# Causal cross-attention followed by a top-2 mixture of eight experts

A Trainium2 kernel in raw Bass, and a series of changes to it. Each change is traced through the code, then its result is given.

The kernel drives each engine with its own instruction stream, and semaphores alone order the streams. Attention runs over `NG = 8` groups of four heads: the tensor engine writes scores, the scalar engine exponentiates them into `p0` and `p1`, the first 128 keys are masked in place, and `values` and `last_values` accumulate a pair of groups in the PSUM bank `av`. The tokens are then routed in two blocks of four tiles: `place` computes slots, the Pool engine scatters rows to DRAM with `send`, and `select_rows` writes selection matrices in SBUF for the experts that are gathered on chip. `gather_on_chip` and `gather_first` multiply rows by those selections into PSUM, with `sel_ready` and the table `SELECTED` telling the tensor engine which selection exists. The experts follow through `up`, `down` and `turn_results`, and their results are collected by indirect DMAs or by `pick_results`.

## The inputs

The reference program's inputs, by name, type and shape:

~~~text
x: float32 [2, 512, 128]
ctx_1024: float32 [2, 154, 128]
g_xattn: float32 [1]
g_ffn: float32 [1]
L0_xattn_Wq: float32 [128, 128]
L0_xattn_Wk: float32 [128, 128]
L0_xattn_Wv: float32 [128, 128]
L0_xattn_Wo: float32 [128, 128]
L0_ffn_Wr: float32 [128, 8]
L0_ffn_W1: float32 [8, 128, 512]
L0_ffn_b1: float32 [8, 512]
L0_ffn_W2: float32 [8, 512, 128]
L0_ffn_b2: float32 [8, 128]
~~~

## The kernel

This version passes the check below. Parts that the changes do not touch are left out, as marked.

~~~python
from contextlib import ExitStack
import concourse.bass as bass
from concourse import mybir
F32 = mybir.dt.float32
F32R = mybir.dt.float32r
BF16 = mybir.dt.bfloat16
F16 = mybir.dt.float16
U32 = mybir.dt.uint32
ALU = mybir.AluOpType
ACT = mybir.ActivationFunctionType
AX = mybir.AxisListType
P = 128
B, S, D = 2, 512, 128
C = 154
H, HD = 16, 8
T = B * S
NT = T // P
QT = S // P
C1 = C - P
CP = P + 32
Q1 = S - P
E, F = 8, 512
FC = F // P
TOPK = 2
CAP = max(1, int(T * 1.25 / E))
SLOTS = TOPK * CAP
ST = -(-SLOTS // P)
STORED = E - 2
PLACES = (E * SLOTS // P + 1) * P
LAST = SLOTS - (ST - 1) * P
ROW = 132
SCALE = float(HD) ** -0.5
NEG = -1e30
EPS = 1e-5
FAR = 8192.0
FINITE = 3e38
NG = 4 * B
VW = 32
ONES_AT = (2 * HD, HD + 1)
SPLIT_FIRST = 4
ON_CHIP = 2
PICKED = 3
PRODUCTS = ((0, 0), (0, 1), (1, 0))
# ... lines 44 to 47 left out
def build(nc, x, ctxT, gx, gf, wqT, wkT, wvT, woT, wr, w1, b1T, w2, b2T, out):
    with ExitStack() as stack:
        def sb(name, shape, dt=F32):
            return stack.enter_context(nc.sbuf_tensor(name, shape, dt))
        def psum(name, shape, dt=F32):
            return stack.enter_context(nc.psum_tensor(name, shape, dt))
        def sem(name):
            return stack.enter_context(nc.semaphore(name))
        slots = nc.dram_tensor("slots", (PLACES, ROW), F32, kind="Internal").ap()
        results = nc.dram_tensor("results", (TOPK * T, D), F32, kind="Internal").ap()
        X = sb("X", [P, NT, D])
        CT = sb("CT", [P, B, P + 4 * 32])
        WKQ = sb("WKQ", [P, 2 * D])
        WK, WQ = WKQ[:, 0:D], WKQ[:, D:2 * D]
        WV, WO = (sb(n, [P, D]) for n in ("WV", "WO"))
        WR = sb("WR", [P, E])
# ... lines 64 to 67 left out
        G = sb("G", [P, 2])
# ... lines 69 to 128 left out
        WOT = wo_wr[:, 0:D]
        WRC = wo_wr[:, D:D + E]
        WOR = sb("WOR", [P, E])
# ... lines 132 to 163 left out
        hT = late[:, 0:2 * FC * SLOTS].rearrange("p (t c s) -> p t c s", t=2, c=FC)
        hT_part = shared[:, 0:2 * 2 * FC * SLOTS].rearrange("p (t w c s) -> p t w c s", t=2, w=2, c=FC)
        w1_part = w1_all[:, :].rearrange("p (e w f) -> p e w f", e=E, w=2)
        w2_low = sb("w2_low", [P, SPLIT_FIRST, 2, FC, D], F32R)
        w2_high = q_pack_all[:, 0:(E - SPLIT_FIRST) * 2 * FC * D].rearrange(
            "p (e w c d) -> p e w c d", e=E - SPLIT_FIRST, w=2, c=FC)
        choice_rows = xn_all[:, :].rearrange("p (k n d) -> p k n d", k=TOPK, n=NT)
        token_row = W1[:, :, :].rearrange("p n f -> p (n f)")
        y_last = W2[:, :, :, :].rearrange("p n c d -> p (n c d)")[:, 0:2 * ST * D].rearrange(
            "p (e n d) -> p e n d", e=2, n=ST)
        sumT = late[:, 0:2 * QT * P].rearrange("p (h q) -> p h q", h=2)
        fin = X
        def pick(e, n):
            return w1_all[:, 2 * F * n:2 * F * n + T] if e == STORED else w2_low[:, n].rearrange("p w c d -> p (w c d)")
        y_part = [pick(e, ST)[:, 0:2 * ST * D].rearrange("p (w n d) -> p w n d", w=2, n=ST)
                  for e in range(STORED, E)]
        SELECTED = {(0, 0): 1, (1, 0): 2, (0, 1): 3, (1, 1): 5, (2, 0): 6, (2, 1): 7}
        def gathered(e):
            return ((sc1, av)[e] if e < ON_CHIP else turn[e % 2])[:, 0:SLOTS]
        def w1_whole(e):
            return W1[:, e % 2] if e < SPLIT_FIRST else w_late[:, e - SPLIT_FIRST, 0]
        def w2_whole(e):
            return W2[:, e % 2] if e < SPLIT_FIRST else w_late[:, e - SPLIT_FIRST, 1].rearrange(
                "p (c d) -> p c d", c=FC)
        def w2_part(e):
            return w2_low[:, e] if e < SPLIT_FIRST else w2_high[:, e - SPLIT_FIRST]
        y = p1[:, :, :].rearrange("p t (n d) -> p t n d", d=D)
        gelu_first = sb("gelu_first", [P, 1])
        yT = sb("yT", [P, 2, ST * P])
        result_of = sb("result_of", [P, E, ST], U32)
        sc = psum("sc", [P, 4, 512])
        sc1 = psum("sc1", [P, 512])
        av = psum("av", [P, 512])
        turn = [psum(f"turn{n}", [P, 512]) for n in range(2)]
        x_in = [sem(f"x_in{b}") for b in range(B)]
# ... lines 199 to 204 left out
        laid = sem("laid")
        vec_step = sem("vec_step")
        var_ready, rstd_ready, xn_ready = sem("var_ready"), sem("rstd_ready"), sem("xn_ready")
        kv_ps, kT_ready, v_ready = (sem(n) for n in ("kv_ps", "kT_ready", "v_ready"))
        minus_ready, k_packed_ps, k_packed = sem("minus_ready"), sem("k_packed_ps"), sem("k_packed")
        q_packed_ps, q_packed = sem("q_packed_ps"), sem("q_packed")
        kT_split, kTr_first, kTr_ready, k_ready = sem("kT_split"), sem("kTr_first"), sem("kTr_ready"), sem("k_ready")
        xnT_ps, xnT_ready, q_ps, q_high, q_ready = (
            sem(n) for n in ("xnT_ps", "xnT_ready", "q_ps", "q_high", "q_ready"))
        turn_full, turn_free = sem("turn_full"), sem("turn_free")
        pack_ready = sem("pack_ready")
        sc_full, sc_free, pv_done = sem("sc_full"), sem("sc_free"), sem("pv_done")
        masked, last_masked = sem("masked"), sem("last_masked")
        oT_ready = sem("oT_ready")
        w_high, w_split, w_late_split = sem("w_high"), sem("w_split"), sem("w_late_split")
        upto_cleared = sem("upto_cleared")
        cleared, zeroed = sem("cleared"), sem("zeroed")
        gate_ready = sem("gate_ready")
        rows_ready = sem("rows_ready")
        onehot_ready, slot_ready = sem("onehot_ready"), sem("slot_ready")
        centre_ready, router_ready, gated_ready = sem("centre_ready"), sem("router_ready"), sem("gated_ready")
        fold_ps, attn_ready, attnT_ps, attnT_ready = (
            sem(n) for n in ("fold_ps", "attn_ready", "attnT_ps", "attnT_ready"))
        x1_ps, x1_copied = sem("x1_ps"), sem("x1_copied")
        first_turned_ps, first_turned = sem("first_turned_ps"), sem("first_turned")
# ... lines 230 to 247 left out
        NPIECES = 4
        blocks = ((0, QT), (QT, NT))
        HALVES = ((QT, QT + 2), (QT + 2, NT))
        FIRST_TURNED, FIRST_PLACED = 5, 6
        ROUTER = {2: "weights", 3: 0, 4: 1}
# ... lines 253 to 256 left out
        FIRST_HEADS = 6
        def maxima_beside(g, n):
            todo = maxima_todo[sum(shares[:g + 1]):sum(shares[:g + 2])]
            cut = (0, 1, 2, 3, 4, 5, None) if g else (0, 1, 2, 4, 5, 6, None)
            return todo[cut[n]:cut[n + 1]]
        FOLD = (3, 5, 7)
# ... lines 263 to 274 left out
        FOLDED, TURNED = (sc[:, 3, :], sc1[:, :]), (sc[:, 0, :], av[:, :])
# ... lines 276 to 285 left out
        def _(sp):
# ... lines 287 to 304 left out
            for e in range(E):
                if 2 <= e < SPLIT_FIRST:
                    sp.wait_ge(w_split, e - 1)
                if e == SPLIT_FIRST:
                    sp.wait_ge(pv_done, NG - 1)
                if e == SPLIT_FIRST + 2:
                    sp.wait_ge(pv_done, NG)
                sp.dma_start(w1_whole(e), w1[e]).then_inc(w_in[e], 16)
                sp.dma_start(w2_whole(e), w2[e].rearrange("(c p) d -> p c d", p=P)).then_inc(w_in[e], 16)
            sp.wait_ge(sent, 16 * NT * TOPK)
            sp.wait_ge(xsT_ps, ON_CHIP)
            for e in (PICKED, *range(PICKED), *range(PICKED + 1, E)):
                r = slice(0, ROW) if e >= PICKED else slice(D, ROW)
# ... lines 318 to 329 left out
        def _(pool):
# ... lines 331 to 358 left out
            def root(tiles, n):
                pool.wait_ge(var_ready, n)
                nc.gpsimd.tensor_tensor(rstd[:, slice(*tiles)], mean_var[:, slice(*tiles), 1],
                                        half[:, slice(*tiles)], ALU.pow).then_inc(rstd_ready, 1)
# ... lines 363 to 426 left out
            def split_weights(n):
# ... lines 428 to 432 left out
                if n % 2:
                    last.then_inc(w_split, 1)
            def later_keys(g):
                pool.wait_ge(sc_free, 3 * g + 2)
                m = p0[:, g % 2, :, 0:P]
                pool.affine_select(out=m, in_=m, compare_op=ALU.is_ge, fill=0.0, base=0,
                                   pattern=[[0, 4], [1, P]], channel_multiplier=-1).then_inc(masked, 1)
            def send(k, t, choices=range(TOPK)):
                pool.wait_ge(slot_ready, k + 1)
                pool.wait_ge(ediff_ready, k + 1)
                pool.wait_ge(rows_ready, 1 if k == 0 else 2 + t - QT)
                for c in (TOPK * t + n for n in choices):
                    nc.gpsimd.indirect_dma_start(
                        out=slots, out_offset=bass.IndirectOffsetOnAxis(ap=slot_of[:, c:c + 1], axis=0),
                        in_=rows[:, t, :], in_offset=None,
                        bounds_check=E * SLOTS - 1, oob_is_err=False).then_inc(sent, 16)
            for g in range(NG - 1):
                if g == FIRST_PLACED:
                    root(blocks[0], 3)
                later_keys(g)
                if g < SPLIT_FIRST:
                    split_weights(2 * g)
                    split_weights(2 * g + 1)
                if g == SPLIT_FIRST:
                    pool.wait_ge(pool_step, steps[0])
                    pool.iota(token_row, pattern=[[1, NT], [NT, P]], base=0, channel_multiplier=0,
                              allow_small_or_imprecise_dtypes=True).then_inc(token_ready, 1)
            pool.wait_ge(laid, 16 * (1 + TOPK))
            pool.wait_ge(consts3, 2)
            for t in range(QT):
                send(0, t)
            root(blocks[1], 4)
            for t in range(QT, NT):
                send(1, t)
            for e in range(STORED):
                pool.wait_ge(index_ready, 1 if e <= ON_CHIP else 2)
                pool.wait_ge(y_ready, e + 1)
                for n in range(ST):
                    m = P if n < ST - 1 else LAST
                    nc.gpsimd.indirect_dma_start(
                        out=results, out_offset=bass.IndirectOffsetOnAxis(ap=result_of[0:m, e, n:n + 1], axis=0),
                        in_=y[0:m, e % 2, n, :], in_offset=None,
                        bounds_check=TOPK * T - 1, oob_is_err=False).then_inc(back[e % 2], 16)
        @block.scalar
        def _(act):
# ... lines 478 to 484 left out
            act.wait_ge(kv_ps, 1)
            act.activation(kT[:, :, :], sc1[:, 0:B * CP], ACT.Copy).then_inc(kT_ready, 1)
            def turned_rows(b):
                act.wait_ge(xnT_ps, b + 1)
                act.activation(xnT[:, b, :], sc[:, b, :], ACT.Copy).then_inc(xnT_ready, 1)
            def high_queries(b):
                act.wait_ge(q_ps, b + 1)
                act.activation(qT[:, 0, b, :], (sc[:, 2, :], sc1[:, :])[b], ACT.Copy).then_inc(q_high, 1)
            turned_rows(0)
            high_queries(0)
# ... lines 495 to 499 left out
            def place_values():
                act.wait_ge(kv_ps, 2)
                act.wait_ge(zeroed, 1)
                act.activation(v0[:, :, :, 0:HD],
                               av[:, 0:B * D].rearrange("p (b h d) -> p b h d", b=B, h=H),
                               ACT.Copy).then_inc(v_ready, 1)
                for j in range(4):
                    q = slice(32 * j, 32 * j + C1)
                    last_keys = av[q, B * D:2 * B * D].rearrange("p (b j i d) -> p b j i d", b=B, j=4, i=4)
                    act.activation(v1[q, :, :, j, 0:HD], last_keys[:, :, j], ACT.Copy).then_inc(v_ready, 1)
            turned_rows(1)
            place_values()
# ... lines 512 to 524 left out
            def copy_values(pair):
# ... lines 526 to 529 left out
                for n in range(pieces):
                    q = slice(S // pieces * n, S // pieces * (n + 1))
                    act.activation(oT[:, pair % 2, q], av[:, q], ACT.Copy).then_inc(oT_ready, 1)
            def exp_of_difference(k):
                tiles = slice(*blocks[k])
# ... lines 535 to 537 left out
            for g in range(NG):
# ... lines 539 to 546 left out
                act.wait_ge(sc_full, 3 * g + 3)
                act.activation(p1[:, t, :], sc1[:, 0:Q1], ACT.Exp, scale=SCALE).then_inc(sc_free, 1)
                if g == FIRST_TURNED:
                    act.wait_ge(first_turned_ps, 1)
                    act.activation(attnT, turn[turns.index(("turned", 0)) % 2][:, :], ACT.Copy).then_inc(first_turned, 1)
                if g == FIRST_PLACED:
                    exp_of_difference(0)
# ... lines 554 to 630 left out
            for h in range(2):
                act.wait_ge(sum_ps, h + 1)
                act.activation(sumT[:, h, :], turn[h][:, :], ACT.Copy).then_inc(sum_copied, 1)
        @block.tensor
        def _(pe):
            uses, full = [0], [0]
            occupied = [None, None]
            def bank(reader=None):
# ... lines 639 to 646 left out
                return turn[n]
            def fill(ps, n):
                for _ in range(n):
                    pe.matmul(ps, identb[:, :], mask_q[:, :, :].rearrange("p h k -> p (h k)"), start=True, stop=True,
                              skip_group_check=True)
# ... lines 652 to 657 left out
            pe.wait_ge(wk_in, 16)
            pe.matmul(sc1[:, 0:B * CP], WK[:, :], CT[:, :, 0:CP], start=True, stop=True).then_inc(kv_ps, 1)
            def queries(b):
                pe.wait_ge(xnT_ready, b + 1)
# ... lines 662 to 689 left out
            def maxima(todo):
                for b, qt, h0, nh, keys in todo:
                    ps = bank()
                    use_of["maxima", 4 * b + h0 // 4] = full[0]
                    if h0 % 4 + nh > 4:
                        use_of["maxima", 4 * b + h0 // 4 + 1] = full[0]
                    o = ps[:, 0:nh * keys].rearrange("p (h k) -> p h k", h=nh)
                    mm = pe.matmul(o, qT[:, 0, b, qt * P:qt * P + P], kTr[:, b, h0:h0 + nh, 0:keys],
                                   start=True, stop=(qt >= 2), skip_group_check=True)
                    if qt == 0:
                        mm = pe.matmul(o, identb[:, :], mask_q[:, 0:nh, :], start=False, stop=True,
                                       skip_group_check=True)
                    if qt == 1:
                        mm = pe.matmul(o[:, :, P:C], identb[:, :], mask_q[:, 0:nh, 0:C1], start=False,
                                       stop=True, skip_group_check=True)
                    mm.then_inc(turn_full, 1)
# ... lines 706 to 726 left out
            def last_scores(g):
                b, i = divmod(g, 4)
                if g:
                    pe.wait_ge(sc_free, 3 * g)
                pe.matmul(sc1[:, 0:Q1], k1[:, b, i].rearrange("p j k -> p (j k)"), q_pack[:, i, b, P:S],
                          start=True, stop=False, skip_group_check=True)
                pe.matmul(sc1[:, 0:32], identb[:, :], mask_k1[:, :], start=False, stop=True,
                          skip_group_check=True).then_inc(sc_full, 1)
            def values(g):
                b, i = divmod(g, 4)
                if g and g % 2 == 0:
                    pe.wait_ge(oT_ready, g // 2)
                pe.wait_ge(sc_free, 3 * g + 3)
                pe.wait_ge(*((masked, g + 1) if g < NG - 1 else (last_masked, 1)))
                for j in range(4):
                    at = VW * (4 * j + i) - HD * (i % 2)
                    pe.matmul(av[32 * j:32 * j + VW, :],
                              v0[:, b].rearrange("p h d -> p (h d)")[:, at:at + VW], p0[:, g % 2, j, :],
                              start=(g % 2 == 0), stop=False, skip_group_check=True)
            def last_values(g):
                b, i = divmod(g, 4)
                at = 4 * VW * i - HD * (i % 2)
                pe.matmul(av[:, P:S], v1[:, b].rearrange("p i j d -> p (i j d)")[:, at:at + 4 * VW], p1[:, g % 2, :],
                          start=False, stop=True, skip_group_check=True).then_inc(pv_done, 1)
            def fold_parts(pair):
                pe.wait_ge(oT_ready, pair + 1)
# ... lines 753 to 757 left out
            def turn_first():
                pe.wait_ge(turn_free, use_of["fold", 1])
                ps = bank((first_turned, 1))
                for t in range(QT):
                    mm = pe.transpose(ps[:, t * P:t * P + P], attn[:, t].rearrange("p n d -> p (n d)"), identf[:, :])
                mm.then_inc(first_turned_ps, 1)
            def project_first(h):
                pe.wait_ge(first_turned, 1)
                pe.wait_ge(gated_ready, 1)
                ps = bank()
                for c in range(2):
                    q = (2 * h + c) * P
                    mm = pe.matmul(ps[:, c * (D + E):(c + 1) * (D + E)], attnT[:, q:q + P], gated, start=(c == 0),
                                   stop=True, skip_group_check=True)
                mm.then_inc(turn_full, 1)
            def count(k):
                tiles = range(*blocks[k])
                here = range(len(tiles))
                pe.wait_ge(consts3, 2)
                ps = bank()
                w = TOPK * E
                behind = range(tiles[0])
                for u in behind:
                    pe.matmul(ps[:, 0:len(tiles) * w].rearrange("p (t c) -> p t c", c=w), ones[:, :],
                              onehot[:, u].rearrange("p k e -> p (k e)").unsqueeze(1)
                              .to_broadcast([P, len(tiles), w]), start=(u == 0), stop=False,
                              skip_group_check=True)
                pe.wait_ge(onehot_ready, k + 1)
                mm = pe.matmul(ps[:, 0:len(tiles) * w], upto[:, :],
                               onehot[:, slice(*blocks[k])].rearrange("p t k e -> p (t k e)"),
                               start=not behind, stop=False, skip_group_check=True)
                for c, u in zip(here, tiles[:-1]):
                    later = len(tiles) - 1 - c
                    mm = pe.matmul(ps[:, (c + 1) * w:len(tiles) * w].rearrange("p (t c) -> p t c", c=w),
                                   ones[:, :], onehot[:, u].rearrange("p k e -> p (k e)").unsqueeze(1)
                                   .to_broadcast([P, later, w]), start=False, stop=True,
                                   skip_group_check=True)
                mm.then_inc(turn_full, 1)
# ... lines 796 to 813 left out
            def pack(g):
                b, i = divmod(g, 4)
                ps = bank((q_packed, g + 1))
                pack_dims(b, i, ps[:, :])
                pe.wait_ge(turn_free, use_of["maxima", g])
                pack_maxima(i, ps).then_inc(q_packed_ps, 1)
            def project_values():
# ... lines 821 to 850 left out
            for g in range(NG + 1):
# ... lines 852 to 859 left out
                if g == 0:
                    pe.wait_ge(k_ready, 1)
                    pe.wait_ge(q_ready, 2)
                if g < NG:
                    last_scores(g)
                if g in FOLD:
                    fold_parts(FOLD.index(g))
                maxima(maxima_beside(g, 2))
                if g == 5:
                    fill(av[:, :], 3)
                if g == FIRST_TURNED:
                    turn_first()
                if g + 1 < NG:
                    pack(g + 1)
                maxima(maxima_beside(g, 3))
                if g == FIRST_TURNED:
                    for h in range(2):
                        project_first(h)
                if g == FIRST_PLACED:
                    count(0)
                if g == 1:
                    pe.wait_ge(v_ready, 5)
                if 1 <= g <= NG:
                    values(g - 1)
                maxima(maxima_beside(g, 4))
                if 1 <= g <= NG:
                    last_values(g - 1)
                maxima(maxima_beside(g, 5))
                if g == 3:
                    pe.wait_ge(k_ready, 2)
                if g in ROUTER:
                    router(ROUTER[g])
            def gather_on_chip(e, k):
                ps = gathered(e)
                pe.wait_ge(sel_ready, SELECTED[e, k])
                if k == 0:
                    pe.wait_ge(sc_free, 3 * NG)
                    pe.wait_ge(oT_ready, NG // 2 + 1)
                if e == ON_CHIP:
                    pe.wait_ge(turn_free, full[0])
                for part, ready in enumerate((rows_high, rows_split)):
                    for t in range(*blocks[k]):
                        pe.wait_ge(ready, 1 if k == 0 else 2 + (t - QT) // 2)
                        mm = pe.matmul(ps, rows_part[:, part, t, :], sel(e, t), start=(t == part == 0),
                                       stop=(t == NT - 1 and part == 1), skip_group_check=True)
                if k:
                    mm.then_inc(xsT_ps, 1)
            def gather_first():
                for first in range(QT, NT, 2):
                    pe.wait_ge(sel_ready, SELECTED[0, 1] + first // 2 - 2)
                    for part, ready in enumerate((rows_high, rows_split)):
                        pe.wait_ge(ready, first // 2)
# ... lines 912 to 922 left out
            def fold_half(h):
                pe.wait_ge(oT_ready, NG // 2 + h)
                for t in range(2 * h, 2 * h + 2):
                    mm = pe.transpose(FOLDED[h][:, t * P:t * P + P], oT[:, 1, t * P:t * P + P], identf[:, :])
# ... lines 927 to 933 left out
            def add_attention(h):
                pe.wait_ge(attnT_ready, h + 1)
                pe.wait_ge(gated_ready, 1)
                for c in range(2):
                    q = (2 * h + c) * P
                    mm = pe.matmul(sc[:, 1 + h, c * (D + E):(c + 1) * (D + E)], attnT[:, q:q + P], gated,
                                   start=False, stop=True, skip_group_check=True)
                mm.then_inc(x1_ps, 1)
            pe.wait_ge(sc_free, 3 * NG)
            add_rows(0)
            for h in range(2):
                fold_half(h)
            turn_attention(0)
            add_rows(1)
            turn_attention(1)
            for h in range(2):
                add_attention(h)
            gather_on_chip(0, 0)
            gather_on_chip(1, 0)
            fill(sc[:, 3, :], 4)
            count(1)
            fill(sc[:, 0, :], 8)
            def gather(e):
                ps = turn[e % 2]
                pe.wait_ge(xs_in[e], 16)
                if e < ON_CHIP + 2:
                    pe.wait_ge(turn_free, full[0])
                else:
                    pe.wait_ge(xsT_ready, e - 1)
                for n in range(ST):
                    m = P if n < ST - 1 else LAST
                    mm = pe.transpose(ps[:, n * P:n * P + m], xs[0:m, e, n, 0:D], identf[0:m, 0:m])
                mm.then_inc(xsT_ps, 1)
            def up(e, finished=None, then_gather=None):
                if e < SPLIT_FIRST:
                    pe.wait_ge(w_split, e + 1)
# ... lines 970 to 985 left out
            def down(e, chunks=range(FC)):
                ps = (sc1, av)[e % 2][:, 0:SLOTS]
                if e >= 2:
                    pe.wait_ge(y_ready, e - 1)
                for c in chunks:
                    if c % 2 == 0:
                        pe.wait_ge(h_split, 2 * e + c // 2 + 1)
                    for wp, hp in PRODUCTS:
                        mm = pe.matmul(ps, w2_part(e)[:, wp, c, :], hT_part[:, e % 2, hp, c, :],
                                       start=(c == 0 and wp == hp == 0), stop=(c == FC - 1 and wp == 1))
                if chunks[-1] == FC - 1:
                    mm.then_inc(yT_ps, 1)
            def turn_results(e):
                pe.wait_ge(yT_ready, e + 1)
                pe.wait_ge(padded, 1)
                for n in range(ST):
                    mm = pe.transpose((sc1, av)[e % 2][:, n * P:n * P + P], yT[:, e % 2, n * P:n * P + P],
                                      identf[:, :])
                mm.then_inc(y_ps, 1)
            gather_first()
            fill(sc[:, 3, :], 4)
            up(0)
            gather_on_chip(1, 1)
            down(0, range(FC // 2))
            up(1)
            down(0, range(FC // 2, FC))
            turn_results(0)
            gather_on_chip(2, 0)
            gather_on_chip(2, 1)
            down(1)
            for e in range(ON_CHIP, E):
                if ON_CHIP < e < E - 1:
                    gather(e + 1)
                up(e, 1 if e == ON_CHIP else e - 2 if e >= ON_CHIP + 2 else None, PICKED if e == ON_CHIP else None)
                if e > ON_CHIP:
                    down(e - 1)
            def pick_results(e, h):
                pe.wait_ge(y_split, e - STORED + 1)
                for n in range(ST):
                    pe.wait_ge(pick_ready, ST * (e - STORED) + n + 1)
                    for part in range(2):
                        mm = pe.matmul(turn[h][:, :], y_part[e - STORED][:, part, n, :],
                                       pick(e, n)[:, h * QT * P:(h + 1) * QT * P],
                                       start=(e == STORED and n == part == 0),
# ... lines 1030 to 1048 left out
        def _(dve):
# ... lines 1050 to 1061 left out
            def statistics(tiles, src):
                for t in range(*tiles):
                    last = dve.bn_stats(stats[:, t, :], src[:, t, :])
                step(last)
                for t in range(*tiles):
                    last = dve.bn_aggr(mean_var[:, t, :], stats[:, t, :])
                step(last)
                v = mean_var[:, slice(*tiles), 1]
                dve.tensor_scalar(v, v, EPS, None, ALU.add).then_inc(var_ready, 1)
            def layernorm(tiles, src, dst, ready):
                norms[0] += 1
                dve.wait_ge(rstd_ready, norms[0])
                for t in range(*tiles):
                    last = dve.tensor_scalar(dst[:, t, 0:D], src[:, t, :], mean_var[:, t, 0:1],
                                             rstd[:, t:t + 1], ALU.subtract, ALU.mult)
                last.then_inc(ready, 1)
            def maxima(todo):
                for b, qt, h0, nh, keys in todo:
                    ps = bank()
                    dve.tensor_reduce(top[:, qt, h0:h0 + nh, 3 * HD],
                                      ps[:, 0:nh * keys].rearrange("p (h k) -> p h k", h=nh),
                                      AX.X, ALU.max).then_inc(turn_free, 1)
            def normalise(pair):
                ps = bank()[:, :].rearrange("p (n d) -> p n d", d=VW)
                step(dve.reciprocal(inv[:, pair], ps[:, :, 2 * HD:2 * HD + 2]))
                dve.tensor_tensor(attn[:, :, pair % 2].rearrange("p t (j r d) -> p t j r d", j=4, r=2),
                                  ps[:, :, 0:2 * HD].rearrange("p (t j) (r d) -> p t j r d", t=QT, r=2),
                                  inv[:, pair].rearrange("p (t j) r -> p t j r", t=QT).unsqueeze(4)
                                  .to_broadcast([P, QT, 4, 2, HD]),
                                  ALU.mult).then_inc(turn_free, 1)
            def router(part):
                ps = bank()
                if part == "weights":
                    dve.tensor_copy(wo_wr[:, :], ps[:, 0:D + E]).then_inc(turn_free, 1)
                    dve.wait_ge(turn_free, uses[0])
                else:
                    tiles = slice(QT * part, QT * part + QT)
                    if part == 0:
                        dve.tensor_copy(WOR[:, :], ps[:, QT * E:QT * E + E])
                    dve.tensor_tensor(given[:, tiles, :], ps[:, 0:QT * E].rearrange("p (t e) -> p t e", e=E),
                                      std[:, tiles].unsqueeze(2).to_broadcast([P, QT, E]),
                                      ALU.mult).then_inc(turn_free, 1)
                    dve.wait_ge(turn_free, uses[0])
                dve.sem_inc(router_ready, 1)
            def add_first(h):
# ... lines 1107 to 1109 left out
                dve.tensor_tensor(logits[:, tiles, :], ps[:, :, D:D + E], given[:, tiles, :],
                                  ALU.add).then_inc(turn_free, 1)
                dve.wait_ge(turn_free, uses[0])
            def largest(k):
                for t in range(*blocks[k]):
# ... lines 1115 to 1139 left out
            def choose(k):
                step(largest(k))
                step(largest_at(k))
                mark(k)
                places_of_experts(k)
            def normalise_half(h):
                n = slice(8 * h, 8 * h + 8)
                ps = FOLDED[h].rearrange("p (n d) -> p n d", d=VW)[:, n]
                dve.wait_ge(fold_ps, h + 1)
                step(dve.reciprocal(inv[:, 3, n], ps[:, :, 2 * HD:2 * HD + 2]))
                dve.tensor_tensor(attn[:, 2 * h:2 * h + 2, 1].rearrange("p t (j r d) -> p t j r d", j=4, r=2),
                                  ps[:, :, 0:2 * HD].rearrange("p (t j) (r d) -> p t j r d", t=2, r=2),
                                  inv[:, 3, n].rearrange("p (t j) r -> p t j r", t=2).unsqueeze(4)
                                  .to_broadcast([P, 2, 4, 2, HD]),
                                  ALU.mult).then_inc(attn_ready, 1)
            def choose_last():
                tiles = range(*blocks[1])
                for h, pair in enumerate(HALVES):
                    dve.wait_ge(x1_ps, h + 1)
                    for t in range(*pair):
                        dve.bn_stats(stats[:, t, :], last_x1(t))
                    for t in range(*pair):
                        last = dve.max(best[:, t, :], last_logits(t))
                step(last)
                for t in tiles:
                    last = dve.bn_aggr(mean_var[:, t, :], stats[:, t, :])
                step(last)
                v = mean_var[:, slice(*blocks[1]), 1]
                dve.tensor_scalar(v, v, EPS, None, ALU.add).then_inc(var_ready, 1)
                for t in tiles:
                    last = dve.max_index(best_at[:, t, :], best[:, t, :], last_logits(t))
                step(last)
                mark(1)
                places_of_experts(1)
            def select_rows(k, e, first=0, last_one=QT, done=True):
                dve.wait_ge(slot_ready, k + 1)
                t0 = blocks[k][0] + first
                t1 = blocks[k][0] + last_one
                shape = [P, t1 - t0, TOPK, CAP]
                if e < ON_CHIP:
                    part = (sel_first, sel_last)[k][:, e, first:last_one]
                else:
                    part = sel_third[k * (1 + first // 2)][:, first % (4 - 2 * k):first % (4 - 2 * k) + last_one - first]
                last = dve.tensor_tensor(part.rearrange("p t (c s) -> p t c s", c=TOPK),
                                         place_no[:, e, :].rearrange("p (c s) -> p c s", c=TOPK).unsqueeze(1)
                                         .to_broadcast(shape),
                                         slot_f[:, TOPK * t0:TOPK * t1].rearrange("p (t c) -> p t c", c=TOPK)
                                         .unsqueeze(3).to_broadcast(shape), ALU.is_equal)
                if done:
                    last.then_inc(sel_ready, 1)
            def low_of_rows(n, t0, t1):
                tiles = slice(t0, t1)
                dve.wait_ge(rows_high, n + 1)
                dve.tensor_tensor(rows_part[:, 1, tiles, :], rows[:, tiles, 0:D], rows_part[:, 0, tiles, :],
                                  ALU.subtract).then_inc(rows_split, 1)
            def scale_difference(k):
                tiles = slice(*blocks[k])
                dve.tensor_tensor(diff[:, tiles], diff[:, tiles], rstd[:, tiles], ALU.mult).then_inc(diff_ready, 1)
            def place(k):
                t0, t1 = blocks[k]
                cols = slice(TOPK * t0, TOPK * t1)
                ps = bank()
                dve.tensor_tensor(picked[:, cols, :],
                                  ps[:, 0:(t1 - t0) * TOPK * E].rearrange("p (c e) -> p c e", e=E),
                                  onehot[:, t0:t1].rearrange("p t k e -> p (t k) e"),
                                  ALU.mult).then_inc(turn_free, 1)
                dve.wait_ge(turn_free, uses[0])
                step(dve.tensor_reduce(rank[:, cols], picked[:, cols, :], AX.X, ALU.add))
                dve.tensor_scalar(over[:, cols], rank[:, cols], float(CAP), FAR, ALU.is_gt, ALU.mult)
                step(dve.tensor_tensor(first[:, cols], first[:, cols], rank[:, cols], ALU.add))
                dve.tensor_tensor(slot_f[:, cols], first[:, cols], over[:, cols], ALU.add)
                dve.tensor_tensor(slot_of[:, cols], first[:, cols], over[:, cols],
                                  ALU.add).then_inc(slot_ready, 1)
# ... lines 1213 to 1234 left out
            dve.wait_ge(zeroed, 2)
            maxima(maxima_first)
            pass_bank()
            low_queries(1)
            def last_later_keys():
                g = NG - 1
                for pair in range(2):
                    heads = slice(2 * pair, 2 * pair + 2)
                    m = p0[:, g % 2, heads, 0:P]
                    dve.wait_ge(sc_free, 3 * g + pair + 1)
                    last = dve.scalar_tensor_tensor(m, m, FINITE, upto[:, :].unsqueeze(1).to_broadcast([P, 2, P]),
                                                    ALU.min, ALU.mult)
                last.then_inc(last_masked, 1)
            for g in range(NG + 1):
                maxima(maxima_beside(g, 0))
                maxima(maxima_beside(g, 1))
                if g in FOLD:
                    normalise(FOLD.index(g))
                maxima(maxima_beside(g, 2))
                if g == FIRST_TURNED:
                    pass_bank()
                if g + 1 < NG:
                    pass_bank()
                maxima(maxima_beside(g, 3))
                if g == FIRST_TURNED:
                    for h in range(2):
                        add_first(h)
                    statistics(blocks[0], x1)
                maxima(maxima_beside(g, 4))
                maxima(maxima_beside(g, 5))
                if g == FIRST_TURNED:
                    choose(0)
                if g == FIRST_PLACED:
                    dve.wait_ge(rstd_ready, 3)
                    scale_difference(0)
                    layernorm(blocks[0], x1, rows, rows_ready)
                    place(0)
                if g == NG - 1:
                    last_later_keys()
                    select_rows(0, 0)
                    low_of_rows(0, *blocks[0])
                if g == 1:
                    dve.wait_ge(rstd_ready, 2)
                    dve.tensor_tensor(std[:, :], mean_var[:, :, 1], rstd[:, :], ALU.mult)
                    dve.tensor_scalar(centre[:, :], identf[:, :], -1.0 / D, None, ALU.add).then_inc(centre_ready, 1)
                    dve.wait_ge(centre_ready, 1)
                if g in ROUTER:
                    router(ROUTER[g])
                if g == SPLIT_FIRST:
                    dve.wait_ge(gate_ready, 1)
                    dve.tensor_scalar(gated[:, 0:D], WO[:, :], gate[:, 0:1], None, ALU.mult)
                    dve.tensor_scalar(gated[:, D:D + E], WOR[:, :], gate[:, 0:1], None,
                                      ALU.mult).then_inc(gated_ready, 1)
            for h in range(2):
                normalise_half(h)
            select_rows(0, 1)
            choose_last()
            dve.wait_ge(rstd_ready, 4)
            last_tiles = slice(*blocks[1])
            dve.scalar_tensor_tensor(shift[:, last_tiles], mean_var[:, last_tiles, 0], -1.0, rstd[:, last_tiles],
                                     ALU.mult, ALU.mult).then_inc(shift_ready, 1)
            scale_difference(1)
            place(1)
            for n, pair in enumerate(HALVES):
                select_rows(1, 0, 2 * n, 2 * n + 2)
                low_of_rows(1 + n, *pair)
            def results_and_weights(batch):
                for e in range(batch.start, batch.stop):
# ... lines 1303 to 1313 left out
            def low_rows(e):
                dve.wait_ge(xsT_high, e + 1)
                dve.tensor_tensor(xsT[:, e % 2, 1, :], gathered(e), xsT[:, e % 2, 0, :],
                                  ALU.subtract).then_inc(xsT_ready, 1)
            def results_out(e):
                dve.wait_ge(y_ps, e + 1)
                dve.wait_ge(weights_ready, 1 if e <= ON_CHIP else 2)
                if 2 <= e < STORED:
                    dve.wait_ge(back[e % 2], 16 * ST * (e // 2))
# ... lines 1323 to 1326 left out
            def split_hidden(e, chunks=range(0, FC, 2)):
                t = e % 2
                if e >= 2:
                    dve.wait_ge(yT_ps, e - 1)
                for c in chunks:
                    dve.wait_ge(h_ready, FC * e + c + 2)
                    h = hT[:, t, c:c + 2, :]
                    if e >= ON_CHIP and c == 0:
                        dve.wait_ge(h_high, e - ON_CHIP + 1)
                    else:
                        step(dve.tensor_copy(hT_part[:, t, 0, c:c + 2, 0:SLOTS], h))
                    dve.tensor_tensor(hT_part[:, t, 1, c:c + 2, 0:SLOTS], h, hT_part[:, t, 0, c:c + 2, 0:SLOTS],
                                      ALU.subtract).then_inc(h_split, 1)
            dve.memset(yT[:, :, SLOTS:ST * P], 0.0).then_inc(padded, 1)
            def low_weights(e):
                dve.wait_ge(w_high, e - SPLIT_FIRST + 1)
# ... lines 1343 to 1345 left out
            def mark_tokens(e, n):
                dve.wait_ge(token_ready, 1)
                dve.tensor_scalar(pick(e, n)[:, :], token_row[:, :], xs[:, e, n, D:D + 1], None,
                                  ALU.is_equal).then_inc(pick_ready, 1)
            def split_results(e):
                i = e - STORED
                dve.wait_ge(y_ready, e + 1)
                step(dve.tensor_copy(y_part[i][:, 0], y_last[:, i]))
                dve.tensor_tensor(y_part[i][:, 1], y_last[:, i], y_part[i][:, 0], ALU.subtract).then_inc(y_split, 1)
            select_rows(1, 1, 0, 2, False)
            low_rows(0)
            select_rows(1, 1, 2, QT)
            select_rows(0, 2)
            split_hidden(0, (0,))
            low_rows(1)
            split_hidden(0, (2,))
            select_rows(1, 2, 0, 2, False)
            select_rows(1, 2, 2, QT)
            split_hidden(1)
            low_rows(2)
            low_weights(SPLIT_FIRST)
            results_and_weights(slice(0, 3))
            results_out(0)
            results_out(1)
            low_rows(3)
# ... lines 1371 to 1410 left out
def kernel(x, ctx_1024, g_xattn, g_ffn, L0_xattn_Wq, L0_xattn_Wk, L0_xattn_Wv, L0_xattn_Wo,
# ... lines 1412 to 1433 left out
    for name, a in arrays.items():
        arrays[name] = a = np.ascontiguousarray(a)
        args.append(nc.dram_tensor(name, a.shape, mybir.dt.from_np(a.dtype), kind="ExternalInput").ap())
    out = nc.dram_tensor("out", (T, D), F32, kind="ExternalOutput").ap()
# ... lines 1438 to 1441 left out
~~~

## The check

Each version is built for the chip and then run in the instruction-level simulator with its race detector on. The run must end, and the outputs must be finite and agree with the reference within bounds. A version can fail by a data race (a PSUM bank conflict among them), a semaphore race, a deadlock, NaN or inf, wrong values, a read of memory that it has not written, or a refusal by the build. The simulator fills memory that was never written with NaN and refuses most reads of bytes that still belong to an earlier tile.

## Change 1, to the kernel above

This one passes the check and is taken as given; some later changes start from it.

~~~diff
--- before.py
+++ after.py
@@ -177,9 +177,9 @@
             return w1_all[:, 2 * F * n:2 * F * n + T] if e == STORED else w2_low[:, n].rearrange("p w c d -> p (w c d)")
         y_part = [pick(e, ST)[:, 0:2 * ST * D].rearrange("p (w n d) -> p w n d", w=2, n=ST)
                   for e in range(STORED, E)]
-        SELECTED = {(0, 0): 1, (1, 0): 2, (0, 1): 3, (1, 1): 5, (2, 0): 6, (2, 1): 7}
+        SELECTED = {(0, 0): 1, (1, 0): 2, (2, 0): 3, (0, 1): 4, (1, 1): 6, (2, 1): 7}
         def gathered(e):
-            return ((sc1, av)[e] if e < ON_CHIP else turn[e % 2])[:, 0:SLOTS]
+            return ((sc1, av)[e] if e < ON_CHIP else turn[(e + 1) % 2])[:, 0:SLOTS]
         def w1_whole(e):
             return W1[:, e % 2] if e < SPLIT_FIRST else w_late[:, e - SPLIT_FIRST, 0]
         def w2_whole(e):
@@ -459,9 +459,11 @@
                               allow_small_or_imprecise_dtypes=True).then_inc(token_ready, 1)
             pool.wait_ge(laid, 16 * (1 + TOPK))
             pool.wait_ge(consts3, 2)
-            for t in range(QT):
+            for t in range(QT - 1):
                 send(0, t)
+            send(0, QT - 1, range(TOPK - 1))
             root(blocks[1], 4)
+            send(0, QT - 1, range(TOPK - 1, TOPK))
             for t in range(QT, NT):
                 send(1, t)
             for e in range(STORED):
@@ -872,15 +874,15 @@
                 if g + 1 < NG:
                     pack(g + 1)
                 maxima(maxima_beside(g, 3))
+                if g == 1:
+                    pe.wait_ge(v_ready, 5)
+                if 1 <= g <= NG:
+                    values(g - 1)
                 if g == FIRST_TURNED:
                     for h in range(2):
                         project_first(h)
                 if g == FIRST_PLACED:
                     count(0)
-                if g == 1:
-                    pe.wait_ge(v_ready, 5)
-                if 1 <= g <= NG:
-                    values(g - 1)
                 maxima(maxima_beside(g, 4))
                 if 1 <= g <= NG:
                     last_values(g - 1)
@@ -896,7 +898,7 @@
                     pe.wait_ge(sc_free, 3 * NG)
                     pe.wait_ge(oT_ready, NG // 2 + 1)
                 if e == ON_CHIP:
-                    pe.wait_ge(turn_free, full[0])
+                    pe.wait_ge(turn_free, use_of["fold", 2])
                 for part, ready in enumerate((rows_high, rows_split)):
                     for t in range(*blocks[k]):
                         pe.wait_ge(ready, 1 if k == 0 else 2 + (t - QT) // 2)
@@ -950,11 +952,12 @@
                 add_attention(h)
             gather_on_chip(0, 0)
             gather_on_chip(1, 0)
-            fill(sc[:, 3, :], 4)
+            fill(sc[:, 3, :], 2)
             count(1)
-            fill(sc[:, 0, :], 8)
+            gather_on_chip(2, 0)
+            fill(sc[:, 0, :], 4)
             def gather(e):
-                ps = turn[e % 2]
+                ps = turn[(e + 1) % 2]
                 pe.wait_ge(xs_in[e], 16)
                 if e < ON_CHIP + 2:
                     pe.wait_ge(turn_free, full[0])
@@ -1010,7 +1013,6 @@
             up(1)
             down(0, range(FC // 2, FC))
             turn_results(0)
-            gather_on_chip(2, 0)
             gather_on_chip(2, 1)
             down(1)
             for e in range(ON_CHIP, E):
@@ -1262,16 +1264,16 @@
                     statistics(blocks[0], x1)
                 maxima(maxima_beside(g, 4))
                 maxima(maxima_beside(g, 5))
-                if g == FIRST_TURNED:
+                if g == FIRST_PLACED:
                     choose(0)
-                if g == FIRST_PLACED:
                     dve.wait_ge(rstd_ready, 3)
                     scale_difference(0)
                     layernorm(blocks[0], x1, rows, rows_ready)
                     place(0)
+                    select_rows(0, 0)
                 if g == NG - 1:
                     last_later_keys()
-                    select_rows(0, 0)
+                    select_rows(0, 1)
                     low_of_rows(0, *blocks[0])
                 if g == 1:
                     dve.wait_ge(rstd_ready, 2)
@@ -1287,7 +1289,7 @@
                                       ALU.mult).then_inc(gated_ready, 1)
             for h in range(2):
                 normalise_half(h)
-            select_rows(0, 1)
+            select_rows(0, 2)
             choose_last()
             dve.wait_ge(rstd_ready, 4)
             last_tiles = slice(*blocks[1])
@@ -1355,7 +1357,6 @@
             select_rows(1, 1, 0, 2, False)
             low_rows(0)
             select_rows(1, 1, 2, QT)
-            select_rows(0, 2)
             split_hidden(0, (0,))
             low_rows(1)
             split_hidden(0, (2,))
~~~

## Change 2, on top of change 1

~~~diff
--- before.py
+++ after.py
@@ -459,11 +459,9 @@
                               allow_small_or_imprecise_dtypes=True).then_inc(token_ready, 1)
             pool.wait_ge(laid, 16 * (1 + TOPK))
             pool.wait_ge(consts3, 2)
-            for t in range(QT - 1):
+            for t in range(QT):
                 send(0, t)
-            send(0, QT - 1, range(TOPK - 1))
             root(blocks[1], 4)
-            send(0, QT - 1, range(TOPK - 1, TOPK))
             for t in range(QT, NT):
                 send(1, t)
             for e in range(STORED):
@@ -1013,6 +1011,7 @@
             up(1)
             down(0, range(FC // 2, FC))
             turn_results(0)
+            gather_on_chip(2, 0)
             gather_on_chip(2, 1)
             down(1)
             for e in range(ON_CHIP, E):
@@ -1264,16 +1263,16 @@
                     statistics(blocks[0], x1)
                 maxima(maxima_beside(g, 4))
                 maxima(maxima_beside(g, 5))
+                if g == FIRST_TURNED:
+                    choose(0)
                 if g == FIRST_PLACED:
-                    choose(0)
                     dve.wait_ge(rstd_ready, 3)
                     scale_difference(0)
                     layernorm(blocks[0], x1, rows, rows_ready)
                     place(0)
-                    select_rows(0, 0)
                 if g == NG - 1:
                     last_later_keys()
-                    select_rows(0, 1)
+                    select_rows(0, 0)
                     low_of_rows(0, *blocks[0])
                 if g == 1:
                     dve.wait_ge(rstd_ready, 2)
@@ -1289,7 +1288,7 @@
                                       ALU.mult).then_inc(gated_ready, 1)
             for h in range(2):
                 normalise_half(h)
-            select_rows(0, 2)
+            select_rows(0, 1)
             choose_last()
             dve.wait_ge(rstd_ready, 4)
             last_tiles = slice(*blocks[1])
@@ -1357,6 +1356,7 @@
             select_rows(1, 1, 0, 2, False)
             low_rows(0)
             select_rows(1, 1, 2, QT)
+            select_rows(0, 2)
             split_hidden(0, (0,))
             low_rows(1)
             split_hidden(0, (2,))
~~~

The change returns `send`, `choose(0)` and the `select_rows` calls to their earlier order and adds a `gather_on_chip(2, 0)` after `turn_results(0)`, keeping the one after `count(1)`. Two things are to be checked: whether each `sel_ready` count in `SELECTED` implies that the `select_rows` call its gather reads from has finished, and whether expert 2's bank of `turn` ends with each block's product counted once.

`SELECTED` is left as in the version it starts from, with `(2, 0): 3`. The vector engine now increments `sel_ready` after `select_rows(0, 0)`, `select_rows(0, 1)`, the two trips of the `HALVES` loop, `select_rows(1, 1, 2, QT)`, `select_rows(0, 2)` and `select_rows(1, 2, 2, QT)`. Count 3 is half of expert 0's block 1. Expert 2's block-0 selection, `sel_third[0]`, is written only before count 6.

The `gather_on_chip(2, 0)` after `count(1)` passes its wait at 3, and none of its other waits concerns `select_rows(0, 2)`. That call also stands behind `low_rows(0)`, which reads `sc1`, and `gather_first` adds expert 0's block 1 there only later. The first matmul reads `sel_third[0]` before anything has written it.

The bank itself is sound: `start=(t == part == 0)` restarts the sum in the second call, so each block counts once. A second fault lies further on: `gather_first` waits for `4 + 6 // 2 - 2 = 5`, an increment that follows `low_rows(0)`. The tensor engine meets the unwritten selection first.

Verdict: it reads memory that it has not written, or goes out of bounds.

Result: the version read memory that it had not written, or went out of bounds.

~~~text
RuntimeError: Attempt to read data for sbuf tensor third_first (id: 75) accessed memory that's uninitialized
~~~

## Change 3, to the kernel above

~~~diff
--- before.py
+++ after.py
@@ -896,7 +896,7 @@
                     pe.wait_ge(sc_free, 3 * NG)
                     pe.wait_ge(oT_ready, NG // 2 + 1)
                 if e == ON_CHIP:
-                    pe.wait_ge(turn_free, full[0])
+                    pe.wait_ge(turn_free, use_of["fold", 2])
                 for part, ready in enumerate((rows_high, rows_split)):
                     for t in range(*blocks[k]):
                         pe.wait_ge(ready, 1 if k == 0 else 2 + (t - QT) // 2)
@@ -950,11 +950,12 @@
                 add_attention(h)
             gather_on_chip(0, 0)
             gather_on_chip(1, 0)
-            fill(sc[:, 3, :], 4)
+            fill(sc[:, 3, :], 2)
             count(1)
-            fill(sc[:, 0, :], 8)
+            gather_on_chip(2, 0)
+            fill(sc[:, 0, :], 4)
             def gather(e):
-                ps = turn[e % 2]
+                ps = turn[(e + 1) % 2]
                 pe.wait_ge(xs_in[e], 16)
                 if e < ON_CHIP + 2:
                     pe.wait_ge(turn_free, full[0])
~~~

The change adds a `gather_on_chip(2, 0)` after `count(1)`, waits there on `use_of["fold", 2]`, shortens two fills and switches the `turn` bank in `gather`. Two things are to be checked: whether `sel_ready` can reach `SELECTED[2, 0]` without work that the tensor engine issues after that call, and whether `gather(e)` writes the bank of `turn` that `gathered(e)` gives its readers.

`SELECTED[2, 0]` is 6. The vector engine's first six increments of `sel_ready` come in this order: `select_rows(0, 0)`, `select_rows(0, 1)`, two trips of the `HALVES` loop, `select_rows(1, 1, 2, QT)`, `select_rows(0, 2)`. Between the fourth and the fifth stands `low_rows(0)`; `select_rows(1, 1, 0, 2, False)` before it adds nothing.

The new call sits after `count(1)` and ahead of `gather_first()`, and its first wait is `pe.wait_ge(sel_ready, SELECTED[e, k])`. The vector engine brings the count to 4 and stops in `low_rows(0)` at `dve.wait_ge(xsT_high, e + 1)`. That wait stands for the high part of `gathered(0)`, the rows in `sc1`. They are complete only when `gather_first` has added expert 0's block 1, since no `gather_on_chip(0, 1)` is called. `gather_first` is queued behind the parked tensor engine, so `sel_ready` stays at 4 and the circle is closed.

`gather(e)` now writes `turn[(e + 1) % 2]`, while `gathered(e)` returns `turn[e % 2]`: expert 3 would be written to `turn[0]` and read from `turn[1]`. This second fault is never reached, because every `gather` is issued after the blocked call.

Verdict: it deadlocks.

Result: the version deadlocked.

~~~text
DeadlockException: Deadlock detected!
simulate(): machine quiescent with 29 timeline(s) still parked — deadlock:
  core 0 I-1245: parked on SemWait { wait: SyncWait { sync_type: semaphore, id: 178, ant_name: Some("sel_ready"), wait_mode: sem_ge_imm, wait_value: Some(6), wait_reg: None }, receive_overhead_ns: 12 }
  core 0 I-2014: parked on SemWait { wait: SyncWait { sync_type: semaphore, id: 189, ant_name: Some("xsT_high"), wait_mode: sem_ge_imm, wait_value: Some(1), wait_reg: None }, receive_overhead_ns: 7 }
  core 0 I-2016: parked on DeviceAcquire { device: Engine { engine: DVE, component: WAIT_STAGE }, role: OTHER, parts: DeviceParts { mask: 65535, mode: 0 } }
  core 0 I-2018: parked on DeviceAcquire { device: Engine { engine: DVE, component: WAIT_STAGE }, role: OTHER, parts: DeviceParts { mask: 65535, mode: 0 } }
[cut]
~~~

## Change 4, on top of change 1

~~~diff
--- before.py
+++ after.py
@@ -1270,10 +1270,9 @@
                     scale_difference(0)
                     layernorm(blocks[0], x1, rows, rows_ready)
                     place(0)
-                    select_rows(0, 0)
                 if g == NG - 1:
                     last_later_keys()
-                    select_rows(0, 1)
+                    select_rows(0, 0)
                     low_of_rows(0, *blocks[0])
                 if g == 1:
                     dve.wait_ge(rstd_ready, 2)
~~~

The change removes `select_rows(0, 0)` after `place(0)` and calls it after `last_later_keys()`, in the place of `select_rows(0, 1)`. Two things are to be checked: whether `sel_ready` reaches every count in `SELECTED` with the matching selection written, and whether `sel_first` holds expert 1's selection when `gather_on_chip(1, 0)` reads it.

Six calls now increment `sel_ready`: `select_rows(0, 0)`, `select_rows(0, 2)`, the two trips of the `HALVES` loop, `select_rows(1, 1, 2, QT)` and `select_rows(1, 2, 2, QT)`. `SELECTED` still gives `(1, 0): 2`, `(2, 0): 3` and `(2, 1): 7`. Count 2 now stands for expert 2's selection in `sel_third[0]`, and count 7 is never reached.

For `k` of 0 and `e` of 1, `select_rows` would write `sel_first[:, 1, 0:4]`. The only call with those arguments was `select_rows(0, 1)`, and no call is left that writes this part. `select_rows(0, 0)` fills `sel_first[:, 0]` alone.

On the tensor engine `gather_on_chip(0, 0)` finds its selection at count 1. `gather_on_chip(1, 0)` then waits for 2, which `select_rows(0, 2)` supplies, and its matmuls take `sel(e, t)` for tiles 0 to 3 from expert 1's half of `sel_first`. No other printed line writes those bytes, so the read is refused there. The missing increment would also block `gather_first`, whose wait for 5 now needs `select_rows(1, 1, 2, QT)` behind `low_rows(0)`, but that call comes later in the same queue.

Verdict: it reads memory that it has not written, or goes out of bounds.

Result: the version read memory that it had not written, or went out of bounds.

~~~text
RuntimeError: Attempt to read data for sbuf tensor parts_all (id: 50) accessed memory that's uninitialized
~~~

## Change 5, on top of change 1

~~~diff
--- before.py
+++ after.py
@@ -459,11 +459,9 @@
                               allow_small_or_imprecise_dtypes=True).then_inc(token_ready, 1)
             pool.wait_ge(laid, 16 * (1 + TOPK))
             pool.wait_ge(consts3, 2)
-            for t in range(QT - 1):
+            for t in range(QT):
                 send(0, t)
-            send(0, QT - 1, range(TOPK - 1))
             root(blocks[1], 4)
-            send(0, QT - 1, range(TOPK - 1, TOPK))
             for t in range(QT, NT):
                 send(1, t)
             for e in range(STORED):
~~~

The change issues both choices of every block-0 tile through `send(0, t)` before `root(blocks[1], 4)`, instead of leaving the last choice until after it. Two things are to be checked: whether no wait inside the block-0 sends depends on the `rstd_ready` increment of `root(blocks[1], 4)`, and whether `sent` reaches `16 * NT * TOPK` with every choice of every tile sent once.

The instruction that moves is one indirect DMA, column `c = 2 * 3 + 1 = 7` of tile 3. The waits of `send(0, t)` are `slot_ready >= 1`, `ediff_ready >= 1` and `rows_ready >= 1`. In the version it starts from, `send(0, 0)` already passes these same three waits ahead of `root(blocks[1], 4)`, so none of them needs that root. `rows_ready` 1, for instance, comes from `layernorm(blocks[0], ...)`, which waits for `rstd_ready` 3 from `root(blocks[0], 3)` inside the Pool loop.

The data of column 7 stand behind the same counts. `place(0)` writes `slot_of` columns 0 to 7 before `slot_ready` 1, and the layernorm writes `rows` tiles 0 to 3 before `rows_ready` 1. `root(blocks[1], 4)` still follows; it waits for `var_ready` 4 from `choose_last`, which waits on no send.

With the default `choices=range(TOPK)`, four block-0 tiles give eight DMAs, columns 0 to 7, and block 1 gives columns 8 to 15. Sixteen DMAs of 16 make 256, exactly `16 * NT * TOPK`, and each choice is sent once.

Verdict: it passes the check.

Result: the version passed the check.

## Change 6, on top of change 1

~~~diff
--- before.py
+++ after.py
@@ -883,6 +883,10 @@
                         project_first(h)
                 if g == FIRST_PLACED:
                     count(0)
+                if g == 1:
+                    pe.wait_ge(v_ready, 5)
+                if 1 <= g <= NG:
+                    values(g - 1)
                 maxima(maxima_beside(g, 4))
                 if 1 <= g <= NG:
                     last_values(g - 1)
~~~

The change adds a call of `values(g - 1)`, with its wait on `v_ready`, after `count(0)`, and keeps the call ahead of `project_first`. Two things are to be checked: whether `av` holds each group's product of `p0` and `v0` exactly once when `pv_done` is incremented, and whether the waits in each `values(g - 1)` call can be met without later tensor-engine work.

In `values(g)` the four matmuls carry `start=(g % 2 == 0)`, and `last_values(g)` then adds the last keys and increments `pv_done`. Each trip from `g = 1` on now calls `values(g - 1)` twice before `last_values(g - 1)`; `project_first` and `count(0)` between them write banks of `turn`. For an even group the second call starts afresh: the Trainium skill's PSUM page says that a first matmul clears the written bits and overwrites. For an odd group `start` is false both times, the bits are set, and the second call adds the same product again.

Groups 1, 3, 5 and 7 thus hold the `p0` product twice and the `p1` product once. The divisors, columns `2 * HD` and `2 * HD + 1`, accumulate in the same matmuls. For queries 0 to 127 only `p0` contributes and the factor cancels. For queries `P:S`, 128 keys weigh double against up to `C1 = 26` keys weighed once, so the ratio is wrong.

The second call's waits on `v_ready`, `oT_ready`, `sc_free` and `masked` or `last_masked` repeat counts that the first call passed. Nothing blocks, and the run ends with wrong attention.

Verdict: it gives wrong values.

Result: the version gave wrong values.

~~~text
output 0 (2, 512, 128): relative error 3.174e-02 (under 2e-2 is asked for); farthest at (0, 259, 9): -0.021176576614379883 for -1.423834204673767
~~~

## Change 7, on top of change 5

~~~diff
--- before.py
+++ after.py
@@ -177,9 +177,9 @@
             return w1_all[:, 2 * F * n:2 * F * n + T] if e == STORED else w2_low[:, n].rearrange("p w c d -> p (w c d)")
         y_part = [pick(e, ST)[:, 0:2 * ST * D].rearrange("p (w n d) -> p w n d", w=2, n=ST)
                   for e in range(STORED, E)]
-        SELECTED = {(0, 0): 1, (1, 0): 2, (2, 0): 3, (0, 1): 4, (1, 1): 6, (2, 1): 7}
+        SELECTED = {(0, 0): 1, (1, 0): 2, (0, 1): 3, (1, 1): 5, (2, 0): 6, (2, 1): 7}
         def gathered(e):
-            return ((sc1, av)[e] if e < ON_CHIP else turn[(e + 1) % 2])[:, 0:SLOTS]
+            return ((sc1, av)[e] if e < ON_CHIP else turn[e % 2])[:, 0:SLOTS]
         def w1_whole(e):
             return W1[:, e % 2] if e < SPLIT_FIRST else w_late[:, e - SPLIT_FIRST, 0]
         def w2_whole(e):
@@ -872,15 +872,15 @@
                 if g + 1 < NG:
                     pack(g + 1)
                 maxima(maxima_beside(g, 3))
-                if g == 1:
-                    pe.wait_ge(v_ready, 5)
-                if 1 <= g <= NG:
-                    values(g - 1)
                 if g == FIRST_TURNED:
                     for h in range(2):
                         project_first(h)
                 if g == FIRST_PLACED:
                     count(0)
+                if g == 1:
+                    pe.wait_ge(v_ready, 5)
+                if 1 <= g <= NG:
+                    values(g - 1)
                 maxima(maxima_beside(g, 4))
                 if 1 <= g <= NG:
                     last_values(g - 1)
@@ -1262,16 +1262,16 @@
                     statistics(blocks[0], x1)
                 maxima(maxima_beside(g, 4))
                 maxima(maxima_beside(g, 5))
+                if g == FIRST_TURNED:
+                    choose(0)
                 if g == FIRST_PLACED:
-                    choose(0)
                     dve.wait_ge(rstd_ready, 3)
                     scale_difference(0)
                     layernorm(blocks[0], x1, rows, rows_ready)
                     place(0)
-                    select_rows(0, 0)
                 if g == NG - 1:
                     last_later_keys()
-                    select_rows(0, 1)
+                    select_rows(0, 0)
                     low_of_rows(0, *blocks[0])
                 if g == 1:
                     dve.wait_ge(rstd_ready, 2)
@@ -1287,7 +1287,7 @@
                                       ALU.mult).then_inc(gated_ready, 1)
             for h in range(2):
                 normalise_half(h)
-            select_rows(0, 2)
+            select_rows(0, 1)
             choose_last()
             dve.wait_ge(rstd_ready, 4)
             last_tiles = slice(*blocks[1])
@@ -1355,6 +1355,7 @@
             select_rows(1, 1, 0, 2, False)
             low_rows(0)
             select_rows(1, 1, 2, QT)
+            select_rows(0, 2)
             split_hidden(0, (0,))
             low_rows(1)
             split_hidden(0, (2,))
~~~

The change restores the earlier `SELECTED`, `gathered`, `values`, `choose(0)` and `select_rows` placements, and keeps the single `gather_on_chip(2, 0)` after `count(1)` and the bank index in `gather`. Two things are to be checked: whether `sel_ready` can reach `SELECTED[2, 0]` without work that the tensor engine issues after that call, and whether `gather(e)` writes the bank of `turn` that `gathered(e)` names.

The restored table has `(2, 0): 6`. With the restored placements the vector engine increments `sel_ready` after `select_rows(0, 0)`, `select_rows(0, 1)` and each trip of the `HALVES` loop, which makes 4. Then come `select_rows(1, 1, 0, 2, False)`, which adds none, `low_rows(0)`, the fifth increment from `select_rows(1, 1, 2, QT)` and the sixth from `select_rows(0, 2)`.

The tensor engine reaches the only `gather_on_chip(2, 0)` after `count(1)` and waits there for 6. `low_rows(0)` waits for `xsT_high >= 1`, the high part of the rows in `gathered(0)`, which is `sc1`. Expert 0's block 1 is added to `sc1` by `gather_first()`, and that call stands behind the blocked gather. The vector engine therefore stays in `low_rows(0)`, the count stays at 4, and neither engine can release the other.

`gathered(e)` is again `turn[e % 2]`, but `gather(e)` keeps `turn[(e + 1) % 2]`, so expert 3 would go to `turn[0]` while `low_rows(3)` reads `turn[1]`. That second fault lies in later calls on the same queue and is not reached.

Verdict: it deadlocks.

Result: the version deadlocked.

~~~text
DeadlockException: Deadlock detected!
simulate(): machine quiescent with 29 timeline(s) still parked — deadlock:
  core 0 I-1245: parked on SemWait { wait: SyncWait { sync_type: semaphore, id: 178, ant_name: Some("sel_ready"), wait_mode: sem_ge_imm, wait_value: Some(6), wait_reg: None }, receive_overhead_ns: 12 }
  core 0 I-1994: parked on SemWait { wait: SyncWait { sync_type: semaphore, id: 189, ant_name: Some("xsT_high"), wait_mode: sem_ge_imm, wait_value: Some(1), wait_reg: None }, receive_overhead_ns: 7 }
  core 0 I-1996: parked on DeviceAcquire { device: Engine { engine: DVE, component: WAIT_STAGE }, role: OTHER, parts: DeviceParts { mask: 65535, mode: 0 } }
  core 0 I-1998: parked on DeviceAcquire { device: Engine { engine: DVE, component: WAIT_STAGE }, role: OTHER, parts: DeviceParts { mask: 65535, mode: 0 } }
[cut]
~~~
